# A change to a kernel

A Trainium2 kernel in raw Bass. Each change is traced through the code before it is run; then its result is given, and at the end why.

## The inputs

From the reference program:

~~~python
kernel_name = 'mk_flamingo_gated_d2_seqx_r4_9aa6df'
~~~

The reference program's inputs, by name, type and shape:

~~~text
x: float32 [8, 256, 512]
ctx_512: float32 [8, 256, 128]
g_xattn: float32 [2]
g_ffn: float32 [2]
L0_ffn_router_w: float32 [512, 8]
L0_ffn_router_b: float32 [8]
L0_ffn_expert_w: float32 [8, 512, 512]
L0_ffn_expert_b: float32 [8, 512]
L0_ffn_out_w: float32 [512, 512]
L0_ffn_out_b: float32 [512]
L1_xattn_Wq: float32 [512, 512]
L1_xattn_Wkv_expand: float32 [1024, 128]
L1_xattn_Wout: float32 [512, 512]
L1_ffn_w_gate_up: float32 [4096, 512]
L1_ffn_w_down: float32 [512, 2048]
~~~

## The kernel

This version passes the check below. Parts that the changes do not touch are left out, as marked.

~~~python
from contextlib import ExitStack
import concourse.bass as bass
from concourse import mybir
P = 128
F32 = mybir.dt.float32
F16 = mybir.dt.float16
ALU = mybir.AluOpType
ACT = mybir.ActivationFunctionType
AX = mybir.AxisListType
B, S, E, L = 8, 256, 512, 128
TILES = B * S // P
ST = S // P
KC = E // P
EPS = 1e-5
X_SCALE = 512.0
W_SCALE = 256.0
# ... lines 17 to 22 left out
PAIRS = 2
X_LOAD = 7
class Norm:
    STEPS = 6
    def __init__(self, nc, mem, tag, t):
        def sb(name, shape, dt):
            return mem.enter_context(nc.sbuf_tensor(f"{tag}_{name}", shape, dt))
        def sem(name):
            return mem.enter_context(nc.semaphore(f"{tag}_{name}"))
# ... lines 32 to 36 left out
        self.xn = sb("xn", [P, ST, E], F32)
# ... lines 38 to 40 left out
    def statistics(self, dve, tile, n):
        for st in range(ST):
            ins = dve.bn_stats(self.bn[:, st, :], self.x[:, tile + st, :])
        ins.then_inc(self.bn_ok, 1)
# ... lines 45 to 62 left out
    def normalise(self, dve, tile, n):
        dve.wait_ge(self.chain, self.STEPS * (n + 1))
        for st in range(ST):
            ins = dve.tensor_scalar(self.xn[:, st, :], self.x[:, tile + st, :], self.mean[:, st:st + 1],
                                    self.rstd[:, st:st + 1], ALU.subtract, ALU.mult)
        ins.then_inc(self.xn_ok, 1)
class Split:
    def __init__(self, nc, mem, tag, slots):
        def sem(name):
            return mem.enter_context(nc.semaphore(f"{tag}_{name}"))
        self.rows = mem.enter_context(nc.sbuf_tensor(f"{tag}_rows", [P, 2, ST, E], F16))
        self.cols = mem.enter_context(nc.sbuf_tensor(f"{tag}_cols", [P, slots, 2, KC, S], F16))
        self.hi_ok, self.lo_ok = sem("hi_ok"), sem("lo_ok")
        self.turned, self.cols_ok = sem("turned"), sem("cols_ok")
    def high(self, act, src):
        act.activation(self.rows[:, 0], src, ACT.Copy).then_inc(self.hi_ok, 1)
    def low(self, dve, src, n):
        dve.wait_ge(self.hi_ok, n + 1)
        dve.tensor_tensor(self.rows[:, 1], src, self.rows[:, 0], ALU.subtract).then_inc(self.lo_ok, 1)
    def turn(self, pe, half, psum, ident):
        for k in range(KC):
            for st in range(ST):
                ins = pe.transpose(psum[:, k, st * P:(st + 1) * P], self.rows[:, half, st, k * P:(k + 1) * P],
                                   ident[:, :])
        ins.then_inc(self.turned, 1)
    def out(self, act, half, psum, par, n):
        act.wait_ge(self.turned, 2 * n + half + 1)
        act.activation(self.cols[:, par, half], psum, ACT.Copy).then_inc(self.cols_ok, 1)
PRODUCTS = ((0, 0), (1, 0), (0, 1))
def project(pe, psum, cols, par, st, weights, k_chunks=KC, more=False):
    last = len(PRODUCTS) * k_chunks - 1
    i = 0
    for k in range(k_chunks):
        for a, b in PRODUCTS:
            ins = pe.matmul(psum, cols[:, par, a, k, st * P:(st + 1) * P], weights[:, b, k, :],
                            start=(i == 0), stop=(i == last and not more))
            i += 1
    return ins
NORM_CONSTS = (0.5, 4.0 / E, 4.0 * EPS, -0.5, 2.0 * X_SCALE)
def phase_attention0(nc, mem, t):
    x, w_e, stage, ident, gates = t["x"], t["w_e"], t["stage"], t["ident"], t["tanh_g"]
    ctx_d, x_d, expert_d = t["ctx_d"], t["x_d"], t["expert_d"]
    GPB = KV0
    NG = PAIRS * GPB
    TRIPS = B // PAIRS
    def sb(name, shape, dt):
        return mem.enter_context(nc.sbuf_tensor("a0_" + name, shape, dt))
    def sem(name):
        return mem.enter_context(nc.semaphore("a0_" + name))
    wscale = sb("wscale", [P, 1], F32)
    ctx = sb("ctx", [P, PAIRS, ST, L], F32)
    norm = Norm(nc, mem, "a0", t)
    xn = norm.xn
    qst = sb("qst", [P, PAIRS, ST, H0, R0], F16)
    kst = sb("kst", [P, ST, KV0, 2 * R0], F16)
    kT = sb("kT", [P, PAIRS, KV0, S], F16)
    vst = sb("vst", [P, PAIRS, ST, KV0, V0], F16)
# ... lines 120 to 122 left out
    p_hi = sb("p_hi", [P, 4, 2, 2, S], F16)
    p_lo = sb("p_lo", [P, 4, 2, 2, S], F16)
    negm = sb("negm", [P, 2, ST, 2, 2], F32)
    oall = sb("oall", [P, PAIRS, ST, H0, V0], F32)
    rec = sb("rec", [P, ST, H0], F32)
# ... lines 128 to 131 left out
    pT = mem.enter_context(nc.psum_tensor("a0_pT", [P, 4, S], F16))
# ... lines 133 to 137 left out
    const_set, qzero = sem("const_set"), sem("qzero")
# ... lines 139 to 141 left out
    qT1_ok, qT2_ok, kT_ok = sem("qT1_ok"), sem("qT2_ok"), sem("kT_ok")
    s1_done, max_ok, mhi_ok, m_ok = sem("s1_done"), sem("max_ok"), sem("mhi_ok"), sem("m_ok")
    s2_done, exp_done = sem("s2_done"), sem("exp_done")
    plo_ok = [sem(f"plo{c}_ok") for c in range(ST)]
    v256_ok, vhi_ok, osum_ok = sem("v256_ok"), sem("vhi_ok"), sem("osum_ok")
    pv_done, o_ok = sem("pv_done"), sem("o_ok")
    rec0_ok, rec_ok, inc_ok, x_ok = sem("rec0_ok"), sem("rec_ok"), sem("inc_ok"), sem("x_ok")
    whi_ok, wscaled, wlo_ok = sem("whi_ok"), sem("wscaled"), sem("wlo_ok")
    PRIME_EXP, PRIME_PV, PRIME_O, PRIME_INC, PRIME_W, PRIME_LO = 2, 2, 1, 1, 2, 1
    with nc.Block() as block:
# ... lines 152 to 171 left out
        def _(pool):
# ... lines 173 to 177 left out
            def v_high_low(par, n):
                src = ctx[:, par].rearrange("p c (g d) -> p (c g) d", d=D0)
                dst = vst[:, par].rearrange("p c g d -> p (c g) d")
                scale = wscale[:, :].unsqueeze(2).to_broadcast([P, ST * KV0, D0])
# ... lines 182 to 187 left out
            def p_low(slot, n):
                pool.wait_ge(exp_done, n * 2 + 2 + PRIME_EXP)
                pool.tensor_tensor(p_lo[:, 2 * slot + 1], p32[:, 1], p_hi[:, 2 * slot + 1],
                                   ALU.subtract).then_inc(plo_ok[1], 1)
            def finish(par, tile, n):
# ... lines 193 to 205 left out
            def split_low(par, e, n):
# ... lines 207 to 211 left out
                hi = w_e[:, e, 0].rearrange("p k n -> p (k n)")
# ... lines 213 to 243 left out
        def _(act):
# ... lines 245 to 263 left out
            def exps(slot, c, n):
                act.wait_ge(s2_done, n * 2 + c + 1)
                if c == 0:
                    act.wait_ge(pv_done, n - 1 + PRIME_PV)
                scale = D0 ** -0.5 / (X_SCALE * W_SCALE)
                act.activation(p_hi[:, 2 * slot + c], pS2[:, c], ACT.Exp, scale=scale)
                act.wait_ge(plo_ok[c], n + PRIME_LO)
                act.activation(p32[:, c], pS2[:, c], ACT.Exp, scale=scale).then_inc(exp_done, 1)
            def split_high(par, e, it):
                act.wait_ge(stage_in[par], it * 16 + 16)
                act.wait_ge(const_set, 5)
                act.activation(w_e[:, e, 0].rearrange("p k n -> p (k n)"),
                               stage[:, par].rearrange("p k n -> p (k n)"), ACT.Copy,
                               scale=W_SCALE).then_inc(whi_ok, 1)
# ... lines 278 to 303 left out
        def _(dve):
# ... lines 305 to 319 left out
            def p_low(slot, n):
                dve.wait_ge(exp_done, n * 2 + 1 + PRIME_EXP)
                dve.tensor_tensor(p_lo[:, 2 * slot], p32[:, 0], p_hi[:, 2 * slot],
                                  ALU.subtract).then_inc(plo_ok[0], 1)
            def q1_out(slot, n):
                dve.wait_ge(t1_done, n + 1)
                dve.tensor_copy(qT1[:, slot], pT[:, 0:2, :]).then_inc(qT1_ok, 1)
            def row_max(st, n, slot):
                dve.wait_ge(s1_done, n * 2 + st + 1)
                dve.tensor_reduce(negm[:, slot, st], pS1[:, :, :, :], AX.X, ALU.max, negate=True).then_inc(max_ok, 1)
            def put_max(par, g, n, slot):
# ... lines 331 to 340 left out
            def o_out(par, g, n):
                dve.wait_ge(pv_done, n + 1 + PRIME_PV)
                dve.tensor_copy(oall[:, par, :, G0 * g:G0 * g + G0, :], o_ps).then_inc(o_ok, 1)
            def row_sums(par, n):
                dve.wait_ge(o_ok, n * GPB + GPB + PRIME_O)
                dve.wait_ge(inc_ok, n + PRIME_INC)
                dve.reciprocal(rec[:, :, :], oall[:, par, :, :, D0]).then_inc(rec0_ok, 1)
                dve.wait_ge(rec0_ok, n + 1)
                dve.tensor_scalar(rec[:, :, :], rec[:, :, :], gates[:, 0:1], 1.0 / W_SCALE, ALU.mult, ALU.mult).then_inc(rec_ok, 1)
# ... lines 350 to 395 left out
        def _(pe):
# ... lines 397 to 421 left out
            def weigh(slot, par, g, n):
# ... lines 423 to 457 left out
            with pe.Fori(0, TRIPS) as it:
                for i in range(NG):
# ... lines 460 to 464 left out
                    p1, g1 = (i + 1) // GPB % 2, (i + 1) % GPB
# ... lines 466 to 495 left out
BIAS_OUT, BIAS_ROUTER, BIAS_ROWS, BIAS_LOW = 8, 9, 10, 32
NE = 8
C_SCALE = 256.0
def phase_experts(nc, mem, t):
    x, w_e, stage, ident, w_small = t["x"], t["w_e"], t["stage"], t["ident"], t["w_small"]
# ... lines 501 to 503 left out
    def sb(name, shape, dt):
        return mem.enter_context(nc.sbuf_tensor("m_" + name, shape, dt))
    def sem(name):
        return mem.enter_context(nc.semaphore("m_" + name))
    norm = Norm(nc, mem, "m", t)
    hid = Split(nc, mem, "m_hid", PAIRS)
    com = Split(nc, mem, "m_com", 1)
# ... lines 511 to 529 left out
    pT = mem.enter_context(nc.psum_tensor("m_pT", [P, 2, KC, S], F16))
# ... lines 531 to 533 left out
    consts_in, zeroed, consts_ok, bias_ok = sem("consts_in"), sem("zeroed"), sem("consts_ok"), sem("bias_ok")
# ... lines 535 to 540 left out
    PRIME_X, PRIME_COLS, PRIME_SMALL = 1, 1, 1
    with nc.Block() as block:
# ... lines 543 to 557 left out
        def _(pool):
# ... lines 559 to 563 left out
            with pool.Fori(0, TRIPS) as it:
                norm.deviation(pool, it * PAIRS + 1)
                raw = stage[:, 0].rearrange("p k n -> p (k n)")
                hi = w_small[:, it, 0].rearrange("p k n -> p (k n)")
# ... lines 568 to 579 left out
        def _(act):
            def gelu(e, st, n):
# ... lines 582 to 585 left out
                act.activation(y[:, slot], pE[:, slot], ACT.Gelu_apprx_tanh,
                               scale=1.0 / (X_SCALE * W_SCALE)).then_inc(gelu_done, 1)
# ... lines 588 to 590 left out
            def hid_high(n):
                act.wait_ge(norm.xn_ok, n + 1)
                hid.high(act, norm.xn[:, :, :])
            def com_high(par, n):
                act.wait_ge(acc_done, (n + 1) * UNITS + RING)
                com.high(act, acc[:, par])
# ... lines 597 to 599 left out
            act.activation(bias_hi[:, :], bias_raw[:, :], ACT.Copy, scale=W_SCALE).then_inc(consts_ok, 1)
            act.activation(rw[:, 0], rw_raw[:, :, :], ACT.Copy, scale=W_SCALE).then_inc(consts_ok, 1)
# ... lines 602 to 631 left out
        def _(dve):
# ... lines 633 to 695 left out
            def update(tile, st, n):
                dve.wait_ge(out_done, n * ST + st + 1)
                dve.wait_ge(rw_ok, 1)
                xt = x[:, tile + st, :]
                dve.scalar_tensor_tensor(xt, pO[:, :], gscale[:, :], xt, ALU.mult, ALU.add).then_inc(x_ok, 1)
            dve.sem_inc(acc_done, RING)
            dve.sem_inc(x_ok, PRIME_X)
# ... lines 703 to 711 left out
            low = slice(BIAS_LOW, BIAS_LOW + BIAS_ROWS)
# ... lines 713 to 716 left out
            dve.drain().then_inc(zeroed, 1)
# ... lines 718 to 749 left out
        def _(pe):
# ... lines 751 to 764 left out
            def combine(st, n):
                pe.wait_ge(com.cols_ok, 2 * n + 2 + PRIME_COLS)
# ... lines 767 to 769 left out
            pe.wait_ge(hid.lo_ok, 1)
# ... lines 771 to 773 left out
            pe.wait_ge(hid.cols_ok, 2)
            route_now(0)
            with pe.Fori(0, TRIPS) as it:
                for par in range(PAIRS):
                    b = it * PAIRS + par
                    pe.wait_ge(hid.cols_ok, 2 * b + 2)
                    for e in range(NE):
                        for st in range(ST):
                            expert(par, e, st, b)
                        if par == 0 and e == 3:
                            pe.wait_ge(hid.lo_ok, b + 2)
                            pe.wait_ge(com.cols_ok, 2 * b + PRIME_COLS)
                            for half in range(2):
                                hid.turn(pe, half, pT[:, half], ident)
                        if par == 0 and e == 4:
                            pe.wait_ge(hid.cols_ok, 2 * b + 4)
                            route(1, b + 1)
                        if par == 1 and e == 1:
                            pe.wait_ge(com.lo_ok, b)
                            for half in range(2):
                                com.turn(pe, half, pT[:, half], ident)
# ... lines 795 to 798 left out
                pe.wait_ge(hid.lo_ok, b + 2)
                for half in range(2):
                    hid.turn(pe, half, pT[:, half], ident)
                pe.wait_ge(hid.cols_ok, 2 * b + 4)
                route(0, b + 1)
                pe.wait_ge(com.lo_ok, b + 1)
                for half in range(2):
                    com.turn(pe, half, pT[:, half], ident)
                for st in range(ST):
                    combine(st, b)
H1, D1 = 16, 32
G1 = 4
R1 = 128
V1 = 2 * D1 + 1
Q1_SCALE, K1_SCALE, V1_SCALE = 64.0, 1024.0, 1024.0
LIFT1 = 627.0
MASK = 32768.0
def phase_attention1(nc, mem, t):
    x, ident, w_small = t["x"], t["ident"], t["w_small"]
    GPB = H1 // G1
    NG = PAIRS * GPB
    TRIPS = B // PAIRS
    W = S + P
    def sb(name, shape, dt):
        return mem.enter_context(nc.sbuf_tensor("a1_" + name, shape, dt))
    def sem(name):
        return mem.enter_context(nc.semaphore("a1_" + name))
# ... lines 826 to 830 left out
    qst = carve(PAIRS * ST * H1 * R1).rearrange("p (a s h r) -> p a s h r", a=PAIRS, s=ST, h=H1)
    kst = carve(ST * H1 * R1).rearrange("p (s h r) -> p s h r", s=ST, h=H1)
    kT = carve(PAIRS * H1 * S).rearrange("p (a h t) -> p a h t", a=PAIRS, h=H1)
    p_hi = carve(2 * G1 * W).rearrange("p (a h w) -> p a h w", a=2, h=G1)
    p_lo = carve(2 * G1 * W).rearrange("p (a h w) -> p a h w", a=2, h=G1)
    vst = carve(PAIRS * ST * H1 * V1).rearrange("p (a s h d) -> p a s h d", a=PAIRS, s=ST, h=H1)
    norm = Norm(nc, mem, "a1", t)
    hid = Split(nc, mem, "a1_hid", 1)
    com = Split(nc, mem, "a1_com", 1)
# ... lines 840 to 846 left out
    oall = sb("oall", [P, ST, H1, V1], F32)
    o32 = sb("o32", [P, ST, H1, D1], F32)
    rec = sb("rec", [P, ST, H1], F32)
# ... lines 850 to 855 left out
    pT = mem.enter_context(nc.psum_tensor("a1_pT", [P, 2, G1, S], F16))
    pO = mem.enter_context(nc.psum_tensor("a1_pO", [P, 512], F32))
    pP = mem.enter_context(nc.psum_tensor("a1_pP", [P, E], F32))
    o_ps = pO[:, 0:G1 * V1].rearrange("p (h d) -> p h d", h=G1)
    pP_heads = pP[:, :].rearrange("p (h d) -> p h d", h=H1)
    pT_cx = pT[:, 0].rearrange("p g t -> p (g t)")[:, 0:2 * S].rearrange("p (a t) -> p a t", a=2)
    ctx_in = [sem(f"ctx{par}_in") for par in range(PAIRS)]
    masks_in, zeroed, const_set, k_const = sem("masks_in"), sem("zeroed"), sem("const_set"), sem("k_const")
    cxhi_ok, cxlo_ok, cx_turned, cx_ok = sem("cxhi_ok"), sem("cxlo_ok"), sem("cx_turned"), sem("cx_ok")
# ... lines 865 to 880 stand in the diff
            def load_ctx(b, par):
                sp.dma_start(ctx[:, par], t["ctx_d"][:, b]).then_inc(ctx_in[par], 16)
            load_ctx(0, 0)
            load_ctx(1, 1)
            sp.dma_start(big_ident[:, :], t["big_ident_d"]).then_inc(masks_in, 16)
            sp.dma_start(mask_row[:, :], t["mask_row_d"]).then_inc(masks_in, 16)
            sp.dma_start(mask_key[:, :], t["mask_key_d"]).then_inc(masks_in, 16)
            with sp.Fori(0, TRIPS) as it:
                for par in range(PAIRS):
                    sp.wait_ge(cxlo_ok, it * PAIRS + par + 1)
                    load_ctx((it * PAIRS + PAIRS + par) % B, par)
            for par in range(PAIRS):
                sp.wait_ge(ctx_in[par], 16 * (TRIPS + 1))
        @block.gpsimd
        def _(pool):
            def p_low(slot, h, n):
                pool.wait_ge(exp_done, G1 * n + h + 1 + PRIME_EXP)
# ... lines 898 to 935 stand in the diff
                act.activation(p32[:, h], pS2[:, h % 2, 0:W], ACT.Exp, scale=scale).then_inc(exp_done, 1)
            def ctx_high(par, loads):
                act.wait_ge(ctx_in[par], 16 * loads)
                act.activation(cx[:, 0], ctx[:, par], ACT.Copy, scale=W_SCALE).then_inc(cxhi_ok, 1)
# ... lines 940 to 960 stand in the diff
                ins.then_inc(pphi_ok, 1)
            def keys_out(par, k, n):
                act.wait_ge(k_turned, 4 * n + k + 1)
                act.activation(kT[:, par, G1 * k:G1 * k + G1, :], pT[:, k % 2], ACT.Copy).then_inc(kT_ok, 1)
            def com_high(n):
# ... lines 966 to 1009 stand in the diff
                dve.wait_ge(cxhi_ok, n + 1)
                dve.scalar_tensor_tensor(cx[:, 1], ctx[:, par], W_SCALE, cx[:, 0],
                                         ALU.mult, ALU.subtract).then_inc(cxlo_ok, 1)
            def low(kind, par, st, uses, highs):
                dve.wait_ge(pphi_ok, highs + 1)
                if kind == "q":
                    dst, hi = qst[:, par, st, :, D1:2 * D1], qst[:, par, st, :, 0:D1]
                    scale = Q1_SCALE / (X_SCALE * W_SCALE)
                elif kind == "k":
                    dst, hi = kst[:, st, :, 2 * D1:3 * D1], kst[:, st, :, 0:D1]
                    scale = K1_SCALE / (W_SCALE * W_SCALE)
                else:
# ... lines 1022 to 1027 stand in the diff
                                  ALU.subtract).then_inc(plo_ok[0], 1)
            def q1_out(slot, n):
                dve.wait_ge(t1_done, n + 1)
                dve.tensor_copy(qT1[:, slot], pT[:, 0]).then_inc(qT1_ok, 1)
            def q2_out(slot, n):
                dve.wait_ge(t2_done, n + 1)
                dve.tensor_copy(qT2[:, slot], pT[:, 1]).then_inc(qT2_ok, 1)
            def row_max(st, slot, n):
                dve.wait_ge(s1_done, 2 * n + st + 1)
                dve.tensor_reduce(negm[:, slot, st], pS1[:, :, 0:(st + 1) * P], AX.X, ALU.max,
                                  negate=True).then_inc(max_ok, 1)
            def put_max(par, g, slot, n):
                dve.wait_ge(max_ok, 2 * n + 2)
                heads = qst[:, par, :, G1 * g:G1 * g + G1, :]
                dve.tensor_scalar(heads[:, :, :, 3 * D1], negm[:, slot], 1.0 / M_SCALE, None,
                                  ALU.mult).then_inc(mhi_ok, 1)
                dve.wait_ge(mhi_ok, n + 1)
                dve.scalar_tensor_tensor(heads[:, :, :, 3 * D1 + 1], negm[:, slot], 1.0 / M_SCALE,
# ... lines 1046 to 1057 stand in the diff
                dve.wait_ge(projected, uses + 1)
                dve.wait_ge(k_const, 1)
                xt = x[:, tile + st, :]
                dve.scalar_tensor_tensor(xt, pP[:, :], gscale[:, :], xt, ALU.mult, ALU.add).then_inc(pp_ok, 1)
            dve.sem_inc(plo_ok[0], PRIME_LO)
            dve.sem_inc(o_ok, PRIME_O)
            norm.statistics(dve, 0, 0)
            dve.tensor_scalar(gscale[:, :], t["tanh_g"][:, 1:2], 1.0 / (V1_SCALE * W_SCALE), None, ALU.mult)
            dve.memset(kst, 0.0).then_inc(t["kzero"], 1)
            dve.wait_ge(t["kzero"], 2)
# ... lines 1068 to 1125 stand in the diff
                for half in range(2):
                    for c in range(ST):
                        ins = pe.transpose(pT_cx[:, half, c * P:(c + 1) * P], cx[:, half, c, :], ident[:, :])
                ins.then_inc(cx_turned, 1)
            def prepare(kind, st, uses):
                pe.wait_ge(pp_ok, uses) if not isinstance(uses, int) or uses else None
                if kind == "q":
                    ins = project(pe, pP[:, :], hid.cols, 0, st, w_small[:, 1])
                else:
                    part = 0 if kind == "k" else 1
                    for k, (a, w) in enumerate(PRODUCTS):
                        ins = pe.matmul(pP[:, :], cxT[:, a, st * P:(st + 1) * P], w_small[:, 3, w, part, :],
                                        start=(k == 0), stop=(k == 2))
                ins.then_inc(projected, 1)
            def turn_keys(k):
                for h in range(G1):
                    for c in range(ST):
                        ins = pe.transpose(pT[:, k % 2, h, c * P:(c + 1) * P], kst[:, c, G1 * k + h, :], ident[:, :])
                ins.then_inc(k_turned, 1)
            def q_turn(bank, par, g, done):
                for h in range(G1):
                    for st in range(ST):
                        ins = pe.transpose(pT[:, bank, h, st * P:(st + 1) * P], qst[:, par, st, G1 * g + h, :],
                                           ident[:, :])
                ins.then_inc(done, 1)
            def scores_by_row(slot, par, g, st):
                for h in range(G1):
                    pe.matmul(pS1[:, h, 0:(st + 1) * P], qT1[0:3 * D1, slot, h, st * P:(st + 1) * P],
                              kT[0:3 * D1, par, G1 * g + h, 0:(st + 1) * P], start=True, stop=False)
# ... lines 1155 to 1157 left out
            def scores_by_key(slot, par, g, h, n):
                pe.wait_ge(exp_done, G1 * n + h - 1 + PRIME_EXP)
                key = kT[:, par, G1 * g + h, :]
                pe.matmul(pS2[:, h % 2, 0:S], key[:, 0:P], qT2[:, slot, h, :], start=True, stop=False)
                pe.matmul(pS2[:, h % 2, 0:P], big_ident[:, :], mask_key[:, :], start=False, stop=True)
                pe.matmul(pS2[:, h % 2, S:W], key[:, P:S], qT2[:, slot, h, P:S], start=True, stop=False)
                pe.matmul(pS2[:, h % 2, S:W], big_ident[:, :], mask_key[:, :], start=False,
                          stop=True).then_inc(s2_done, 1)
# ... lines 1166 to 1172 stand in the diff
                        for half, probs in enumerate((p_hi, p_lo)):
                            ins = pe.matmul(o_ps[:, h, :], probs[:, slot, h, at:at + P],
                                            vst[:, par, c, G1 * g + h, :],
# ... lines 1176 to 1184 stand in the diff
            pe.wait_ge(hid.cols_ok, 2)
# ... lines 1186 to 1277 stand in the diff
FC = FF // P
H_SCALE = 256.0
def phase_feed_forward(nc, mem, t, out_d):
    x, stage, ident, w_gu, w_d = t["x"], t["stage"], t["ident"], t["w_e"], t["w_d"]
    TRIPS = B // PAIRS
    UNITS = FC // 2
    MATS = 3 * FM
    def sb(name, shape, dt):
        return mem.enter_context(nc.sbuf_tensor("f_" + name, shape, dt))
    def sem(name):
        return mem.enter_context(nc.semaphore("f_" + name))
    norm = Norm(nc, mem, "f", t)
    hid = Split(nc, mem, "f_hid", PAIRS)
    sg = sb("sg", [P, 2, 2, S], F32)
    h32 = sb("h32", [P, 2, 2, S], F32)
    hp = t["w_small"][:, 0:2].rearrange("p m a k n -> p (m a k n)").rearrange("p (a c s) -> p a c s", a=2, c=FC)
# ... lines 1294 to 1297 left out
    pT = mem.enter_context(nc.psum_tensor("f_pT", [P, 2, KC, S], F16))
# ... lines 1299 to 1305 left out
    with nc.Block() as block:
        @block.sync
        def _(sp):
# ... lines 1309 to 1313 left out
            with sp.Fori(0, B) as b:
                sp.wait_ge(x_ok, b * ST + ST + PRIME)
                sp.dma_start(out_d[:, bass.ds(b * ST, ST), :], x[:, bass.ds(b * ST, ST), :]).then_inc(sent, 16)
            sp.wait_ge(sent, 16 * B)
        @block.gpsimd
        def _(pool):
# ... lines 1320 to 1323 left out
            pool.sem_inc(hlo_ok, PRIME)
            norm.deviation(pool, 0)
            with pool.Fori(0, TRIPS) as it:
                for par in range(PAIRS):
                    b = it * PAIRS + par
                    for u in range(UNITS):
                        h_low(u % 2, u, b)
                        if u == 0:
                            norm.deviation(pool, b + 1)
        @block.scalar
        def _(act):
            def silu(slot, u, n):
# ... lines 1336 to 1338 left out
                act.activation(sg[:, slot], pG[:, slot], ACT.Silu,
                               scale=1.0 / (X_SCALE * W_SCALE)).then_inc(silu_done, 1)
            def h_high(slot, u, n):
# ... lines 1342 to 1344 left out
                act.activation(hp[:, 0, 2 * u:2 * u + 2, :], h32[:, slot], ACT.Copy).then_inc(hhi_ok, 1)
            def hid_high(n):
                act.wait_ge(norm.xn_ok, n + 1)
                hid.high(act, norm.xn[:, :, :])
            act.sem_inc(silu_done, PRIME)
            for m in range(MATS):
                act.wait_ge(stage_in[m % 2], 16 * (m // 2 + 1))
                act.activation(pair_of(m)[:, 0], stage[:, m % 2], ACT.Copy, scale=W_SCALE).then_inc(whi_ok, 1)
# ... lines 1353 to 1369 left out
        def _(dve):
# ... lines 1371 to 1376 left out
            def update(tile, st, n):
                dve.wait_ge(down_done, n * ST + st + 1 + PRIME)
                dve.wait_ge(gs_ok, 1)
                xt = x[:, tile + st, :]
                dve.scalar_tensor_tensor(xt, pD[:, st], gscale[:, :], xt, ALU.mult, ALU.add).then_inc(x_ok, 1)
            dve.sem_inc(h_ok, PRIME)
            dve.sem_inc(x_ok, PRIME)
# ... lines 1384 to 1407 left out
        def _(pe):
# ... lines 1409 to 1424 left out
            def down(st, n):
                pe.wait_ge(x_ok, n * ST + st - 1 + PRIME)
                i, last = 0, FC * len(PRODUCTS) - 1
# ... lines 1428 to 1433 left out
            pe.sem_inc(down_done, PRIME)
            pe.wait_ge(hid.lo_ok, 1)
            for half in range(2):
                hid.turn(pe, half, pT[:, half], ident)
            with pe.Fori(0, TRIPS) as it:
                for par in range(PAIRS):
                    b = it * PAIRS + par
                    pe.wait_ge(hid.cols_ok, 2 * b + 2)
                    pe.wait_ge(wlo_ok, MATS)
                    for u in range(UNITS):
                        gate_up(par, u % 2, u, b)
                        if u == 3:
                            pe.wait_ge(hid.lo_ok, b + 2)
# ... lines 1447 to 1451 left out
def program(nc, a, out, debug_phase=None):
    with ExitStack() as mem:
        def sb(name, shape, dt):
            return mem.enter_context(nc.sbuf_tensor(name, shape, dt))
        def sem(name):
            return mem.enter_context(nc.semaphore(name))
# ... lines 1458 to 1461 left out
        t["ident"] = sb("ident", [P, P], F16)
# ... lines 1463 to 1470 left out
        nc.scalar.dma_start(t["ident"][:, :], a["ident"]).then_inc(t["ident_in"], 16)
# ... lines 1472 to 1487 left out
            t["w_small"] = sb("w_small", [P, 4, 2, KC, E], F16)
# ... lines 1489 to 1535 left out
~~~

## The check

Each version is built for the chip and then run in the instruction-level simulator with its race detector on. The run must end, and the outputs must be finite and agree with the reference within bounds. A version can fail by a data race, a semaphore race, a deadlock, NaN or inf, wrong values, a read of memory that it has not written, or a refusal by the build. The simulator fills memory that was never written with NaN and refuses most reads of bytes that still belong to an earlier tile. The race detector takes semaphore waits and drains, with what follows from them, as order. Queue order serves between TensorE's matmuls and transposes, except in the row-tile case below; on another engine it does not order a compute instruction's write after an earlier compute instruction's read, whatever the distance. It also counts as data races, when nothing orders them, two engines on one PSUM bank and 32-partition quadrant, reads included; two matmuls from different row tiles of one tiling mode into one bank and quadrant; and two Pool instructions in which different Q7 cores both read or both write the same 16 partitions, the cores being counted from each operand's start partition. A wait on an engine's compute instruction covers its earlier compute instructions. Most reads of SBUF or PSUM bytes last written under another tensor's name are refused, padding included.

## Change 1, to the kernel above

~~~diff
--- before.py
+++ after.py
@@ -865,16 +865,19 @@
     projected, pphi_ok, pp_ok = sem("projected"), sem("pphi_ok"), sem("pp_ok")
     k_turned, kT_ok = sem("k_turned"), sem("kT_ok")
     t1_done, t2_done, qT1_ok, qT2_ok = sem("t1_done"), sem("t2_done"), sem("qT1_ok"), sem("qT2_ok")
+    dup_ok = sem("dup_ok")
     s1_done, max_ok, mhi_ok, m_ok = sem("s1_done"), sem("max_ok"), sem("mhi_ok"), sem("m_ok")
     s2_done, exp_done = sem("s2_done"), sem("exp_done")
     plo_ok = [sem("plo_dve"), sem("plo_pool")]
     pv_done, o_ok = sem("pv_done"), sem("o_ok")
     rec_ok, osum_ok, o32_ok = sem("rec_ok"), sem("osum_ok"), sem("o32_ok")
-    PRIME_EXP, PRIME_LO, PRIME_PV, PRIME_O, PRIME_COLS, PRIME_SUM = 2, 2, 4, 1, 1, 1
-    PREP, USES = 6, PAIRS * 8
-    def use(it, i, k):
-        before = {1: 0, 2: 4, 5: 6, 6: 10, 7: 12, NG: 14}[i]
-        return PREP + it * USES + before + k
+    PRIME_EXP, PRIME_LO, PRIME_PV, PRIME_O = 2, 2, 4, 1
+    STEP_USES = (("k", 0), ("k", 1)), (("v", 0), ("q", 0)), (("v", 1), ("q", 1)), (("out", 0), ("out", 1))
+    PREP = 6
+    def use(g, k):
+        return PREP + 2 * g + k
+    def high_count(b, j, k):
+        return PREP * (b + 1) + 2 * j + k
     with nc.Block() as block:
         @block.sync
         def _(sp):
@@ -898,38 +901,43 @@
                 pool.tensor_tensor(p_lo[:, slot, h], p32[:, h], p_hi[:, slot, h],
                                    ALU.subtract).then_inc(plo_ok[1], 1)
             def finish(n):
-                pool.wait_ge(rec_ok, 2 * n + 2)
+                pool.wait_ge(rec_ok, n + 1)
                 pool.tensor_tensor(o32[:, :, :, :], oall[:, :, :, 0:D1], oall[:, :, :, D1 + 1:],
                                    ALU.add).then_inc(osum_ok, 1)
-                pool.wait_ge(osum_ok, n + 1 + PRIME_SUM)
+                pool.wait_ge(osum_ok, n + 1)
                 pool.tensor_tensor(o32[:, :, :, :], o32[:, :, :, :],
                                    rec[:, :, :].unsqueeze(3).to_broadcast([P, ST, H1, D1]),
                                    ALU.mult).then_inc(o32_ok, 1)
             pool.sem_inc(plo_ok[1], PRIME_LO)
-            pool.sem_inc(osum_ok, PRIME_SUM)
-            pool.memset(qst, 0.0).then_inc(zeroed, 1)
+            pool.memset(qst, 0.0)
+            pool.memset(vst, 0.0)
+            pool.memset(p_hi[:, 1], 1.0)
+            pool.memset(p_lo[:, 1], 0.0)
+            pool.memset(oall[:, :, :, :], 0.0).then_inc(zeroed, 1)
             pool.wait_ge(zeroed, 1)
             pool.memset(qst[:, :, :, :, 3 * D1 + 2:3 * D1 + 3], LIFT1)
+            pool.memset(oall[:, :, :, D1:D1 + 1], 1.0)
             pool.memset(vst[:, :, :, :, D1:D1 + 1], 1.0).then_inc(const_set, 1)
             norm.deviation(pool, 0)
+            norm.deviation(pool, 1)
             with pool.Fori(0, TRIPS) as it:
                 for i in range(NG):
                     par, j = divmod(i, GPB)
                     g, b = it * NG + i, it * PAIRS + par
-                    if j == 0:
-                        norm.deviation(pool, b + 1)
+                    if j == 2:
+                        norm.deviation(pool, b + 2)
                     for h in (2, 3):
                         p_low(i % 2, h, g)
-                    if i == GPB:
-                        finish(it * PAIRS)
-                finish(it * PAIRS + 1)
+                    if j == 0:
+                        finish(b)
+            finish(B)
         @block.scalar
         def _(act):
             def exps(slot, h, n):
                 u = G1 * n + h
                 act.wait_ge(s2_done, u + 1)
                 if h == 0:
-                    act.wait_ge(pv_done, 2 * (n - 1) + PRIME_PV)
+                    act.wait_ge(pv_done, 2 * n + PRIME_PV)
                 scale = D1 ** -0.5 / (Q1_SCALE * K1_SCALE)
                 act.activation(p_hi[:, slot, h], pS2[:, h % 2, 0:W], ACT.Exp, scale=scale)
                 act.wait_ge(plo_ok[h // 2], 2 * n + h % 2 + 1)
@@ -940,21 +948,20 @@
             def hid_high(n):
                 act.wait_ge(norm.xn_ok, n + 1)
                 hid.high(act, norm.xn[:, :, :])
-            def turned_out(n):
+            def hid_out(n):
                 for half in range(2):
                     hid.out(act, half, pT[:, half], 0, n)
+            def ctx_out(n):
                 act.wait_ge(cx_turned, n + 1)
                 act.activation(cxT[:, :, :], pT_cx, ACT.Copy).then_inc(cx_ok, 1)
             def high(kind, par, st, uses):
                 act.wait_ge(projected, uses + 1)
                 if kind == "q":
-                    for a in (0, 2):
-                        ins = act.activation(qst[:, par, st, :, a * D1:(a + 1) * D1], pP_heads, ACT.Copy,
-                                             scale=Q1_SCALE / (X_SCALE * W_SCALE))
+                    ins = act.activation(qst[:, par, st, :, 0:D1], pP_heads, ACT.Copy,
+                                         scale=Q1_SCALE / (X_SCALE * W_SCALE))
                 elif kind == "k":
-                    for a in (0, 1):
-                        ins = act.activation(kst[:, st, :, a * D1:(a + 1) * D1], pP_heads, ACT.Copy,
-                                             scale=K1_SCALE / (W_SCALE * W_SCALE))
+                    ins = act.activation(kst[:, st, :, 0:D1], pP_heads, ACT.Copy,
+                                         scale=K1_SCALE / (W_SCALE * W_SCALE))
                 else:
                     ins = act.activation(vst[:, par, st, :, 0:D1], pP_heads, ACT.Copy,
                                          scale=V1_SCALE / (W_SCALE * W_SCALE))
@@ -966,44 +973,55 @@
                 act.wait_ge(o32_ok, n + 1)
                 com.high(act, o32[:, :, :, :].rearrange("p s h d -> p s (h d)"))
             act.sem_inc(exp_done, PRIME_EXP)
-            act.sem_inc(com.cols_ok, PRIME_COLS)
             ctx_high(0, 1)
             hid_high(0)
-            turned_out(0)
+            hid_out(0)
+            ctx_out(0)
             act.wait_ge(k_const, 1)
             act.wait_ge(const_set, 1)
             for n, (kind, st) in enumerate(PREPARE):
                 high(kind, 0, st, n)
             for k in range(4):
                 keys_out(0, k, 0)
+            ctx_high(1, 1)
+            hid_high(1)
+            hid_out(1)
+            ctx_out(1)
             with act.Fori(0, TRIPS) as it:
                 for i in range(NG):
                     par, j = divmod(i, GPB)
                     g, b = it * NG + i, it * PAIRS + par
+                    if j == 3:
+                        hid_high(b + 2)
+                    exps(i % 2, 0, g)
+                    if j < 3:
+                        kind, st = STEP_USES[j][0]
+                        high(kind, 1 - par, st, use(g, 0))
+                    exps(i % 2, 1, g)
+                    if j == 2:
+                        for k in (2, 3):
+                            keys_out(1 - par, k, b + 1)
+                        com_high(b)
+                    if j == 3:
+                        hid_out(b + 2)
+                    exps(i % 2, 2, g)
+                    if j < 3:
+                        kind, st = STEP_USES[j][1]
+                        high(kind, 1 - par, st, use(g, 1))
+                    if j == 0:
+                        ctx_high(par, it + 2)
                     if j == 1:
-                        hid_high(b + 1)
-                    for h in range(3):
-                        exps(i % 2, h, g)
-                    if j == 0:
-                        ctx_high(1 - par, it + 1 + par)
-                    if j == 1:
-                        turned_out(b + 1)
-                        for k in range(4):
-                            high(*PREPARE[k][:1], 1 - par, PREPARE[k][1], use(it, i, k))
+                        for k in (0, 1):
+                            keys_out(1 - par, k, b + 1)
                     if j == 2:
-                        high("q", 1 - par, 0, use(it, i, 0))
-                        high("q", 1 - par, 1, use(it, i, 1))
-                        for k in range(4):
-                            keys_out(1 - par, k, b + 1)
-                    if i == 6:
-                        com_high(b - 1)
-                    if i == 7:
                         for half in range(2):
-                            com.out(act, half, pT[:, half], 0, b - 1)
+                            com.out(act, half, pT[:, half], 0, b)
+                    if j == 3:
+                        ctx_out(b + 2)
                     exps(i % 2, 3, g)
-                com_high(it * PAIRS + 1)
-                for half in range(2):
-                    com.out(act, half, pT[:, half], 0, it * PAIRS + 1)
+            com_high(B)
+            for half in range(2):
+                com.out(act, half, pT[:, half], 0, B)
         @block.vector
         def _(dve):
             def ctx_low(par, n):
@@ -1022,6 +1040,10 @@
                     dst, hi = vst[:, par, st, :, D1 + 1:], vst[:, par, st, :, 0:D1]
                     scale = V1_SCALE / (W_SCALE * W_SCALE)
                 dve.scalar_tensor_tensor(dst, pP_heads, scale, hi, ALU.mult, ALU.subtract).then_inc(pp_ok, 1)
+                if kind == "q":
+                    dve.tensor_copy(qst[:, par, st, :, 2 * D1:3 * D1], hi).then_inc(dup_ok, 1)
+                elif kind == "k":
+                    dve.tensor_copy(kst[:, st, :, D1:2 * D1], hi).then_inc(dup_ok, 1)
             def p_low(slot, h, n):
                 dve.wait_ge(exp_done, G1 * n + h + 1 + PRIME_EXP)
                 dve.tensor_tensor(p_lo[:, slot, h], p32[:, h], p_hi[:, slot, h],
@@ -1046,12 +1068,12 @@
                                          heads[:, :, :, 3 * D1], ALU.mult, ALU.subtract).then_inc(m_ok, 1)
             def o_out(st, g, n, batch):
                 if g == 0 and st == 0:
-                    dve.wait_ge(osum_ok, batch + PRIME_SUM)
+                    dve.wait_ge(osum_ok, batch + 1)
                 dve.wait_ge(pv_done, 2 * n + st + 1 + PRIME_PV)
                 dve.tensor_copy(oall[:, st, G1 * g:G1 * g + G1, :], o_ps).then_inc(o_ok, 1)
             def row_sums(n):
-                dve.wait_ge(o_ok, (n + 1) * GPB * ST + PRIME_O)
-                dve.reciprocal(rec[:, :, :], oall[:, :, :, D1]).then_inc(rec_ok, 2)
+                dve.wait_ge(o_ok, (n * GPB + 1) * ST + PRIME_O)
+                dve.reciprocal(rec[:, :, :], oall[:, :, :, D1]).then_inc(rec_ok, 1)
             def com_low(n):
                 com.low(dve, o32[:, :, :, :].rearrange("p s h d -> p s (h d)"), n)
             def update(tile, st, uses):
@@ -1068,58 +1090,56 @@
             dve.memset(kst[:, :, :, 3 * D1:3 * D1 + 3], M_SCALE).then_inc(k_const, 1)
             ctx_low(0, 0)
             norm.normalise(dve, 0, 0)
+            norm.statistics(dve, ST, 1)
             hid.low(dve, norm.xn[:, :, :], 0)
             for n, (kind, st) in enumerate(PREPARE):
                 low(kind, 0, st, n, n)
+            ctx_low(1, 1)
+            norm.normalise(dve, ST, 1)
+            hid.low(dve, norm.xn[:, :, :], 1)
             q1_out(0, 0)
             row_max(0, 0, 0)
             row_max(1, 0, 0)
             put_max(0, 0, 0, 0)
             q2_out(0, 0)
+            dve.wait_ge(const_set, 1)
             with dve.Fori(0, TRIPS) as it:
                 for i in range(NG):
                     par, j = divmod(i, GPB)
                     g, b = it * NG + i, it * PAIRS + par
                     p1, g1, s1 = (i + 1) // GPB % 2, (i + 1) % GPB, (i + 1) % 2
+                    if j == 3:
+                        hid.low(dve, norm.xn[:, :, :], b + 2)
+                    q1_out(s1, g + 1)
+                    for k in range(2):
+                        kind, st = STEP_USES[j][k]
+                        if k == 1:
+                            p_low(i % 2, 0, g)
+                            row_max(0, s1, g + 1)
+                            o_out(0, (i - 1) % GPB, g, b - 1 if j else b)
+                            p_low(i % 2, 1, g)
+                            row_max(1, s1, g + 1)
+                            put_max(p1, g1, s1, g + 1)
+                        if kind == "out":
+                            update(((b - 1) * ST + TILES) % TILES, st, use(g, k))
+                        else:
+                            low(kind, 1 - par, st, use(g, k), high_count(b, j, k))
+                    o_out(1, (i - 1) % GPB, g, b)
                     if j == 0:
-                        norm.statistics(dve, ((b + 1) * ST) % TILES, b + 1)
+                        row_sums(b)
+                        ctx_low(par, b + 2)
                     if j == 1:
-                        hid.low(dve, norm.xn[:, :, :], b + 1)
-                    q1_out(s1, g + 1)
-                    p_low(i % 2, 0, g)
-                    row_max(0, s1, g + 1)
-                    if i >= 1:
-                        o_out(0, (i - 1) % GPB, g - 1, b - (1 if j == 0 else 0))
-                    p_low(i % 2, 1, g)
-                    row_max(1, s1, g + 1)
-                    put_max(p1, g1, s1, g + 1)
-                    if i >= 1:
-                        o_out(1, (i - 1) % GPB, g - 1, b - (1 if j == 0 else 0))
-                    if i == GPB:
-                        row_sums(b - 1)
-                    highs = PREP * (b + 1)
-                    if j == 0:
-                        ctx_low(1 - par, b + 1)
-                        norm.normalise(dve, ((b + 1) * ST) % TILES, b + 1)
-                    if j == 1:
-                        for k in range(4):
-                            low(PREPARE[k][0], 1 - par, PREPARE[k][1], use(it, i, k), highs + k)
+                        norm.statistics(dve, ((b + 2) * ST) % TILES, b + 2)
                     if j == 2:
-                        for k in range(2):
-                            low("q", 1 - par, k, use(it, i, k), highs + 4 + k)
-                    if i == 6:
-                        com_low(b - 1)
-                    if i == 7:
-                        for st in range(ST):
-                            update((b - 1) * ST, st, use(it, i, st))
+                        com_low(b)
+                        norm.normalise(dve, ((b + 2) * ST) % TILES, b + 2)
                     q2_out(s1, g + 1)
-                last = it * PAIRS + 1
-                for st in range(ST):
-                    o_out(st, GPB - 1, it * NG + NG - 1, last)
-                row_sums(last)
-                com_low(last)
-                for st in range(ST):
-                    update(last * ST, st, use(it, NG, st))
+            for st in range(ST):
+                o_out(st, GPB - 1, B * GPB, B)
+            row_sums(B)
+            com_low(B)
+            for st in range(ST):
+                update((B - 1) * ST, st, use(B * GPB, st))
         @block.tensor
         def _(pe):
             def turn_context():
@@ -1166,7 +1186,7 @@
             def weigh(slot, par, g, st, n):
                 if st == 0:
                     for k in range(2):
-                        pe.wait_ge(plo_ok[k], 2 * n + 2 + PRIME_LO)
+                        pe.wait_ge(plo_ok[k], 2 * n + PRIME_LO)
                 pe.wait_ge(o_ok, 2 * n + st + PRIME_O)
                 for h in range(G1):
                     for c, at in ((0, 0),) if st == 0 else ((0, P), (1, S)):
@@ -1176,9 +1196,19 @@
                                             start=(c == 0 and half == 0), stop=(c == st and half == 1))
                 ins.then_inc(pv_done, 1)
             pe.sem_inc(pv_done, PRIME_PV)
-            pe.wait_ge(hid.lo_ok, 1)
-            for half in range(2):
-                hid.turn(pe, half, pT[:, half], ident)
+            def turn_hid(n):
+                pe.wait_ge(hid.lo_ok, n + 1)
+                for half in range(2):
+                    hid.turn(pe, half, pT[:, half], ident)
+            def turn_com(n):
+                pe.wait_ge(com.lo_ok, n + 1)
+                for half in range(2):
+                    com.turn(pe, half, pT[:, half], ident)
+            def output(st, n, uses):
+                pe.wait_ge(com.cols_ok, 2 * n + 2)
+                pe.wait_ge(pp_ok, uses)
+                project(pe, pP[:, :], com.cols, 0, st, w_small[:, 2]).then_inc(projected, 1)
+            turn_hid(0)
             pe.wait_ge(cxlo_ok, 1)
             pe.wait_ge(hid.cols_ok, 1)
             turn_context()
@@ -1186,92 +1216,93 @@
             pe.wait_ge(cx_ok, 1)
             for n, (kind, st) in enumerate(PREPARE):
                 prepare(kind, st, n)
-            pe.wait_ge(pp_ok, PREP)
+            pe.wait_ge(dup_ok, 4)
             for k in range(4):
                 if k >= 2:
                     pe.wait_ge(kT_ok, k - 1)
                 turn_keys(k)
-            pe.wait_ge(kT_ok, 3)
+            pe.wait_ge(kT_ok, 4)
+            turn_hid(1)
+            pe.wait_ge(hid.cols_ok, 3)
+            pe.wait_ge(cxlo_ok, 2)
+            turn_context()
+            pe.wait_ge(cx_ok, 2)
             q_turn(0, 0, 0, t1_done)
             pe.wait_ge(qT1_ok, 1)
-            pe.wait_ge(kT_ok, 4)
             pe.wait_ge(masks_in, 48)
             scores_by_row(0, 0, 0, 0)
             pe.wait_ge(max_ok, 1)
             scores_by_row(0, 0, 0, 1)
             pe.wait_ge(m_ok, 1)
+            pe.wait_ge(hid.cols_ok, 4)
             q_turn(1, 0, 0, t2_done)
+            pe.wait_ge(const_set, 1)
             with pe.Fori(0, TRIPS) as it:
                 for i in range(NG):
                     par, j = divmod(i, GPB)
                     g, b = it * NG + i, it * PAIRS + par
                     p1, g1, s1 = (i + 1) // GPB % 2, (i + 1) % GPB, (i + 1) % 2
+                    def use_bank(k):
+                        kind, st = STEP_USES[j][k]
+                        if kind == "out":
+                            output(st, b, use(g, k))
+                        else:
+                            prepare(kind, st, use(g, k))
+                    def weigh_before(st):
+                        weigh((i - 1) % 2, (i - 1) // GPB % 2, (i - 1) % GPB, st, g)
                     pe.wait_ge(qT2_ok, g + 1)
                     scores_by_key(i % 2, par, j, 0, g)
-                    if i == 0:
-                        pe.wait_ge(com.cols_ok, 2 * PAIRS * it + PRIME_COLS)
+                    if j == 0:
+                        pe.wait_ge(cx_ok, b + 2)
                     if j == 2:
-                        pe.wait_ge(cx_ok, b + 2)
+                        pe.wait_ge(kT_ok, 4 * (b + 1) + 1)
                     if j == 3:
-                        pe.wait_ge(pp_ok, use(it, i - 1, 2))
-                        pe.wait_ge(kT_ok, 4 * (b + 1) + 4)
+                        pe.wait_ge(com.cols_ok, 2 * b + 1)
+                        pe.wait_ge(dup_ok, 4 * (b + 2))
                     q_turn(0, p1, g1, t1_done)
+                    use_bank(0)
                     scores_by_key(i % 2, par, j, 1, g)
                     pe.wait_ge(qT1_ok, g + 2)
                     pe.wait_ge(max_ok, 2 * g + 2)
                     scores_by_row(s1, p1, g1, 0)
-                    if i >= 1:
-                        weigh((i - 1) % 2, (i - 1) // GPB, (i - 1) % GPB, 0, g - 1)
+                    if j == 2:
+                        for k in (2, 3):
+                            turn_keys(k)
+                    if j == 3:
+                        turn_hid(b + 2)
+                    weigh_before(0)
                     scores_by_key(i % 2, par, j, 2, g)
                     pe.wait_ge(max_ok, 2 * g + 3)
                     scores_by_row(s1, p1, g1, 1)
-                    if i >= 1:
-                        weigh((i - 1) % 2, (i - 1) // GPB, (i - 1) % GPB, 1, g - 1)
+                    use_bank(1)
+                    weigh_before(1)
                     if j == 1:
-                        pe.wait_ge(hid.lo_ok, b + 2)
-                        for half in range(2):
-                            hid.turn(pe, half, pT[:, half], ident)
-                        pe.wait_ge(cxlo_ok, b + 2)
-                        pe.wait_ge(hid.cols_ok, 2 * b + 3)
+                        pe.wait_ge(dup_ok, 4 * (b + 1) + 2)
+                        for k in (0, 1):
+                            turn_keys(k)
+                    if j == 2:
+                        pe.wait_ge(kT_ok, 4 * (b + 1) + 4)
+                        turn_com(b)
+                    if j == 3:
+                        pe.wait_ge(cxlo_ok, b + 3)
+                        pe.wait_ge(hid.cols_ok, 2 * (b + 2) + 1)
                         turn_context()
-                        pe.wait_ge(cx_ok, b + 2)
-                        for k in range(4):
-                            prepare(*PREPARE[k], use(it, i, k))
-                    if j == 2:
-                        pe.wait_ge(hid.cols_ok, 2 * b + 4)
-                        prepare("q", 0, use(it, i, 0))
-                        turn_keys(0)
-                        prepare("q", 1, use(it, i, 1))
-                        turn_keys(1)
-                        for k in (2, 3):
-                            pe.wait_ge(kT_ok, 4 * (b + 1) + k - 1)
-                            turn_keys(k)
-                    if i == 7:
-                        pe.wait_ge(com.lo_ok, b)
-                        for half in range(2):
-                            com.turn(pe, half, pT[:, half], ident)
-                        pe.wait_ge(com.cols_ok, 2 * b + PRIME_COLS)
-                        for st in range(ST):
-                            pe.wait_ge(pp_ok, use(it, i, st))
-                            project(pe, pP[:, :], com.cols, 0, st, w_small[:, 2]).then_inc(projected, 1)
                     scores_by_key(i % 2, par, j, 3, g)
                     pe.wait_ge(m_ok, g + 2)
                     if j == 1:
-                        pe.wait_ge(hid.cols_ok, 2 * b + 4)
+                        pe.wait_ge(kT_ok, 4 * (b + 1) + 2)
                     if j == 2:
-                        pe.wait_ge(kT_ok, 4 * (b + 1) + 4)
+                        pe.wait_ge(com.cols_ok, 2 * b + 2)
+                    if j == 3:
+                        pe.wait_ge(hid.cols_ok, 2 * (b + 2) + 2)
                     q_turn(1, p1, g1, t2_done)
-                last = it * PAIRS + 1
-                for st in range(ST):
-                    weigh((NG - 1) % 2, 1, GPB - 1, st, it * NG + NG - 1)
-                pe.wait_ge(com.lo_ok, last + 1)
-                pe.wait_ge(qT2_ok, it * NG + NG + 1)
-                for half in range(2):
-                    com.turn(pe, half, pT[:, half], ident)
-                pe.wait_ge(com.cols_ok, 2 * last + 2 + PRIME_COLS)
-                for st in range(ST):
-                    pe.wait_ge(pp_ok, use(it, NG, st))
-                    project(pe, pP[:, :], com.cols, 0, st, w_small[:, 2]).then_inc(projected, 1)
+            for st in range(ST):
+                weigh(1, 1, GPB - 1, st, B * GPB)
+            pe.wait_ge(qT2_ok, B * GPB + 1)
+            pe.wait_ge(qT1_ok, B * GPB + 1)
+            turn_com(B)
+            for st in range(ST):
+                output(st, B, use(B * GPB, st))
 PREPARE = (("k", 0), ("v", 0), ("k", 1), ("v", 1), ("q", 0), ("q", 1))
 FF = 2048
 FM = FF // E
~~~

### Trace

1. The diff, in order.
- Names: `dup_ok` is new; `PRIME_COLS` and `PRIME_SUM` go; `STEP_USES`, `use(g, k) = 6 + 2g + k` and `high_count` replace the old count.
- Pool: `finish(n)` waits `rec_ok` n+1 and `osum_ok` n+1. Memsets of `vst`, `p_hi[:, 1]`, `p_lo[:, 1]` and `oall` are added. `finish(b)` runs at j == 0, and the deviation runs two batches ahead.
- ScalarE: `exps` waits for `pv_done` 2n+4. The second copies of q and k go. Highs, `keys_out`, `com_high` and the context work are spread over the steps.
- VectorE: copies under `dup_ok`; `o_out` waits `osum_ok` batch+1; `row_sums` is recounted; the loop is rewritten with an epilogue.
- TensorE: `weigh` waits `plo_ok` 2n+2. Transposes into both `pT` banks, uses of `pP` and `weigh_before` move.

2. New startup writes. The memsets on Pool end in `.then_inc(zeroed, 1)`, and `pool.wait_ge(zeroed, 1)` precedes the ones in `oall[..., D1]`, `vst[..., D1]` and the LIFT1 column. ScalarE waits `const_set` before its first `high`; VectorE and TensorE wait it before their loops. At g = 0 `weigh_before` takes slot (-1)%2 = 1, par 1, head group 3: p_hi is 1, p_lo is 0, vst is 0 apart from its ones column. Everything read has been written. `oall` has values 0 and a positive divisor, so the dummy `finish(0)` gives 0, and the update at b = 0 adds 0 to tiles 14 and 15. The values are harmless.

3. Are the `pP` counts consistent? At g = 0 the uses are 6 and 7, at g = 13 they are 32 and 33, at g = 31 they are 68 and 69; the epilogue has 70 and 71. Each `low` or `update` raises `pp_ok` by one, and the prologue leaves 6. `high_count(0, 0, 0)` is 6 and `high_count(0, 2, 1)` is 11, six highs per batch, so batch 1 starts at 12. The counts close.

4. Do the moved halves arrive in time? `dup_ok` reaches 4 in the prologue. Steady order is k0, k1, then q0, then q1. TensorE waits 4(b+1)+2 before `turn_keys(0)` and 4(b+2) before the next batch's first `q_turn`: 6 and 8 for b = 0, 34 and 36 for b = 7. Each copy is issued after its `low`, so the wait covers both. `hi` was waited through `pphi_ok`. This closes.

5. Bank 0 of `pT` before `q_turn(0)`: at j = 0 the wait is `cx_ok` b+2, at j = 2 `kT_ok` 4(b+1)+1, at j = 3 `com.cols_ok` 2b+1; at j = 1 the previous `qT1_ok` g+2 wait did it. Bank 1 before `q_turn(1)`: j = 1 waits keys +2, j = 2 waits `com.cols_ok` 2b+2, j = 3 waits `hid.cols_ok` 2(b+2)+2, and j = 0 has the `qT2_ok` wait. `turn_com` follows a wait for all four keys. No bank is read by another engine while TensorE writes it.

6. Context loads: `ctx_high(par, it + 2)` waits 32 at it = 0 and 80 at it = 3. SP makes 1 + 4 loads per par, each after the matching `cxlo_ok`. The epilogue wait 16*5 = 80 agrees.

7. PV pipeline: at step g TensorE waits `plo_ok` 2g+2, which is prime 2 plus the lows of steps up to g-1. `o_ok` needed is 2g+st+1, present after g steps. `o_out` waits `pv_done` 2g+st+5, met by prime 4 plus this step's weighs. `exps` waits 2g+4, so the slot's last reader at step g-1 is done. No cycle shows here.

8. The reuse of `oall`. Pool's `finish(b)` is issued at j == 0 after step 4b's two `p_low` calls, waits `rec_ok` b+1, reads `oall[:, :, :, 0:D1]` and `oall[:, :, :, D1 + 1:]`, and raises `osum_ok` to b+1. The first overwrite of head group 0 comes at j == 1: `o_out(0, (i - 1) % GPB, g, b - 1 if j else b)`. With j = 1 the group is 0 and batch is b-1, so `dve.wait_ge(osum_ok, batch + 1)` asks for b. There is no prime any more.
- b = 0, g = 1: it asks 0, met at once; `finish(0)` gives 1.
- b = 3, g = 13: it asks 3; `finish(3)` gives 4.
- b = 7, g = 29: it asks 7; `finish(7)` gives 8.
The wait covers only the preceding batch's finish. At j = 0, where the argument would be b, the group is 3 and the branch is not taken.

9. Does another wait place `finish(b)` before that write? On VectorE between `row_sums(b)` and the write stand `cxhi_ok`, `t2_done`, `t1_done`, `pphi_ok`, `exp_done`, `s1_done`, `max_ok`-type waits and `pv_done` 2g+5. TensorE's weigh at g = 4b+1 waits `plo_ok[1]` 2g+2, whose last increment is step 4b's `p_low`, issued before `finish(b)`. ScalarE at step 4b+1 waits at most 2n+2 on `plo_ok[1]`, the same increment. `o32_ok` is first waited by `com_high(b)` at j = 2, and `chain` by `normalise` at j = 2; both are later. Pool's next `p_low` increments, which would cover the finish, are waited only in step 4b+2. Nothing closes it.

10. Bytes: the write is `oall[:, 0, 0:4, :]`, all 65 columns; Pool reads columns 0:32 and 33:65 of the same heads. They overlap on two engines. The reciprocal's read of column D1 on VectorE is also followed by this write with no wait on `rec_ok` or on the finish behind it, and queue order does not serve there.

11. Epilogue: `o_out(st, 3, 32, 8)` takes no `osum_ok` wait, but writes group 3 only after `finish(7)`, long covered. `row_sums(8)` waits 33*2+1 = 67, which is reached. It completes.

12. Weighing: startup data, bank turns, counts and liveness hold on the printed lines. The `osum_ok` threshold is one short in every batch, and the unordered pair exists already at g = 1 on any schedule. The race detector goes by order rather than by timing, so the forecast is a data race on `oall`, ahead of any wrong values it might cause.

Verdict before the run: it fails with a data race (chance of passing: 4 in 100).

### Result

The version failed with a data race.

~~~text
RaceCondition: Single-core race (core 0)
WRITE(a1_oall) without proper synchronization with prior op READ(a1_oall) which is Pool instruction #370, but this WRITE is only synchronized with Pool instructions through #369.
Prior Instruction I-4552 :  PL TensorTensor wait:S[a1_rec_ok]>=R[Pool_tmp_4549] out=[dt.float32@a1_o32_set:[[1024, 128], [1, 1024]]] in=[dt.float32@a1_oall_set:[[2080, 128], [65, 32], [1, 32]], dt.float32@a1_oall_set+33:[[2080, 128], [65, 32], [1, 32]]] op=AluOpType.add  update:S[a1_osum_ok]++1
Current Instruction I-5377 : DVE TensorCopy wait:S[a1_pv_done]>=R[DVE_tmp_5374] out=[dt.float32@a1_oall_set:[[2080, 128], [1, 260]]] in=[dt.float32@a1_pO_set:[[512, 128], [1, 260]]]  update:S[a1_o_ok]++1
~~~

## Trying a fix

Steps 8 to 10 found this: the message's Pool #370 is `finish`'s first add reading `a1_oall`; DVE I-5377 is `o_out` writing 260 columns, head group 0. The argument `b - 1 if j else b` makes its wait one short; passing `b` demands the current finish.

~~~diff
--- before.py
+++ after.py
@@ -1117,5 +1117,5 @@
                             p_low(i % 2, 0, g)
                             row_max(0, s1, g + 1)
-                            o_out(0, (i - 1) % GPB, g, b - 1 if j else b)
+                            o_out(0, (i - 1) % GPB, g, b)
                             p_low(i % 2, 1, g)
                             row_max(1, s1, g + 1)
~~~

At j == 1 VectorE now waits `osum_ok` b+1, raised by `finish(b)` after its read of `oall`; that also covers the reciprocal through `rec_ok`. `finish(b)` needs only `row_sums(b)` and the exps of step 4b, all issued before VectorE's new wait, so no cycle appears. Head groups 1 to 3 follow in VectorE's order, covered by the same wait. The other recounted semaphores close on the printed lines; a second fault in left-out lines remains the risk. Chance of passing: 88 in 100.

The patched version passed the check.

The run confirms the cause and the count: with plain `b` VectorE asks `osum_ok` b+1 and the check passes; the patched version was not run on a chip. The patch cures the fault and keeps the whole change, giving up only the overlap of the write with the first add of `finish(b)`, which reads `oall`. The forecast's "needs only `row_sums(b)` and the exps of step 4b" is too narrow: those exps in turn wait for TensorE's `s2_done` and Pool's `plo_ok`.

## Why change 1 failed

The deciding rule is the check's: waits and drains, with what follows from them, make order, and an overwrite needs order after the read it replaces.

The kernel before the change also asked b+1 at this write, but one of those counts was primed and `finish(b - 1)` was the finish then needed, so the wait covered it. The change dropped the prime and renumbered `finish`, so that b+1 counts now mean `finish(b)`, but at j == 1 it also lowered the argument from b to b - 1, and the wait asks only b.

The Trainium skill's architecture page calls unsynchronised access by independent engines a real hazard, so a late Pool could read the new batch's data; not run on a chip.

The trace in hindsight. The forecast was right, by the right cause: step 8 found the short threshold and step 9 excluded other orders, which the message and the patched version's pass bear out. Step 7 is false in "present after g steps": for st = 1 the wait is 2g+2, while g steps give 2g+1; this step's `o_out(0)` supplies the last. Step 10 is false in "queue order does not serve there" as a second hazard: the reciprocal precedes `q2_out` of step 4b, TensorE waits `qT2_ok` 4b+2 before `q_turn`, and `q1_out` waits that turn's `t1_done`, so the write is ordered after it. Step 6 is false in "each after the matching `cxlo_ok`": the first load of each par is issued before the loop with no wait, and only the four in the loop wait for `cxlo_ok`; its counts of 32 and 80 hold. Step 9 is also false in listing "`max_ok`-type waits" between `row_sums(b)` and the write: step 4b's `put_max` stands before `row_sums(b)` and step 4b+1's stands after `o_out(0)`; its conclusion is unaffected. The patched version's pass agrees with the closings on banks, counts and liveness as far as a simulator shows. `chain` in step 9 rests on left-out lines.

To carry over. When a change drops a semaphore's prime and renumbers its producer, recount each consumer's threshold against the exact increment that follows the read being protected, here `osum_ok` b+1 for `finish(b)`.
